# A change to a kernel

A Trainium2 kernel in Tile. Each change is traced through the code before it is run; then its result is given, and at the end why.

## The inputs

From the reference program:

~~~python
kernel_name = 'mk_flamingo_gated_d2_seqx_r4_af06a6'
~~~

The reference program's inputs, by name, type and shape:

~~~text
x: float32 [2, 1024, 256]
ctx_2048: float32 [2, 77, 512]
mask_BxS2_if0: int32 [2, 77]
g_xattn: float32 [2]
g_ffn: float32 [2]
L0_xattn_W_in: float32 [256, 256]
L0_xattn_b_in: float32 [256]
L0_xattn_g_res: float32 [256]
L0_xattn_g_init: float32 [512]
L0_ffn_Wr: float32 [256, 8]
L0_ffn_br: float32 [8]
L0_ffn_W1: float32 [8, 256, 1024]
L0_ffn_b1: float32 [8, 1024]
L0_ffn_W2: float32 [8, 1024, 256]
L0_ffn_b2: float32 [8, 256]
L1_xattn_w_qkv: float32 [768, 256]
L1_xattn_w_proj: float32 [256, 256]
L1_xattn_b_proj: float32 [256]
L1_ffn_gate_w: float32 [32, 256]
L1_ffn_w1: float32 [32, 256, 192]
L1_ffn_w3: float32 [32, 256, 192]
L1_ffn_w2: float32 [32, 192, 256]
L1_ffn_e_bias: float32 [32]
~~~

## The kernel

This version passes the check below. Parts that the changes do not touch are left out, as marked.

~~~python
import math
from contextlib import ExitStack
import numpy as np
import concourse.bacc as bacc
import concourse.bass as bass
import concourse.tile as tile
from concourse import bass_utils, mybir
from concourse.bass import ds
F32 = mybir.dt.float32
F16 = mybir.dt.float16
BF16 = mybir.dt.bfloat16
I32 = mybir.dt.int32
AF = mybir.ActivationFunctionType
ALU = mybir.AluOpType
AX = mybir.AxisListType
PSUM = bass.MemoryType.PSUM
DRAM = bass.MemoryType.DRAM
P = 128
D = 256
S = 1024
T = 2048
NT = T // P
NC2 = 77
REG = 2048
def row_words(k):
    return D + 3 * k
E0, K0, H0 = 8, 2, 1024
E1, K1, I1 = 32, 4, 192
W1N = 8 * I1 + 3 * D
NS0 = (T * K0 + E0 * (P - 1)) // P
NS1 = (T * K1 + E1 * (P - 1)) // P
BIG = float(1 << 18)
EPS = 1e-5
NH, HD = 16, 16
NKT = S // P + 1
VW = 17
CLIM = 800.0
KR, KW = 99, 100
C_ID, C_US, C_ONE, C_LTI, C_LMT = 0, 128, 256, 384, 512
C_J = C_LMT + NC2
C_P = C_J + 96
C_E = C_P + 1
C_EC = C_E + 32
C_BLK = C_EC + 1
C_N = C_BLK + 8
Q_WIN, Q_GR, Q_BIN, Q_GI, Q_BR, Q_G4, Q_EB, Q_BP, Q_WR, Q_GW, Q_N = (
    0, 512, 514, 770, 1026, 1034, 1038, 1070, 1326, 1342, 1406)
def make_consts():
    c = np.zeros((P, C_N), np.float32)
    i = np.arange(P)
    c[:, C_ID:C_ID + P] = np.eye(P)
    c[:, C_US:C_US + P] = i[:, None] < i[None, :]
    c[:, C_ONE:C_ONE + P] = 1.0
    c[:, C_LTI:C_LTI + P] = i[:, None] <= i[None, :]
    logp = -0.001
    dt = -math.log(-math.expm1(logp))
    a = math.exp(-dt)
    b = math.exp(logp)
    q = np.arange(NC2)
    d = q[None, :] - q[:, None]
    with np.errstate(over="ignore", under="ignore"):
        c[:NC2, C_LMT:C_LMT + NC2] = np.where(d >= 0, b * a ** np.maximum(d, 0).astype(np.float64), 0.0)
# ... lines 63 to 68 left out
def drain(g):
    for _ in g:
        pass
class Chain:
    def __init__(self, gens):
        self.gens = list(gens)
    def add(self, g):
        self.gens.append(g)
    def step(self):
        while self.gens:
# ... lines 79 to 81 left out
            except StopIteration:
                self.gens.pop(0)
# ... lines 84 to 87 left out
class Prog:
    def __init__(self, nc, tc, io, stop=None):
        self.nc, self.tc, self.io, self.stop = nc, tc, io, stop
    def rsqrt(self, pool, v, n):
# ... lines 92 to 96 left out
        nc.vector.tensor_scalar(y[:].bitcast(I32), t[:], -1.0, float(0x5F3759DF), ALU.mult, ALU.add)
# ... lines 98 to 102 left out
    def stats(self, pool, xs, mul, add):
        nc = self.nc
        n = len(xs)
        mv = pool.tile([P, n, 2], F32, tag="ln_mv", name="ln_mv")
        v = pool.tile([P, n], F32, tag="ln_v", name="ln_v")
        for i, x in enumerate(xs):
            st = pool.tile([P, 6], F32, tag="ln_st", name="ln_st")
            nc.vector.bn_stats(st[:], x)
            nc.vector.bn_aggr(mv[:, i, :], st[:])
        nc.vector.tensor_scalar(v[:], mv[:, :, 1], mul, add, ALU.mult, ALU.add)
        return mv, self.rsqrt(pool, v[:], n)
# ... lines 114 to 127 left out
    def split3(self, pool, dst, src, shape):
# ... lines 129 to 131 left out
        nc.vector.tensor_tensor(r[:], src, dst[0], ALU.subtract)
        nc.vector.tensor_copy(dst[1], r[:])
        nc.vector.tensor_tensor(dst[2], r[:], dst[1], ALU.subtract)
    def setup(self, cp):
        nc, io = self.nc, self.io
        self.x = cp.tile([P, NT, D], F32, name="xres")
        xv = io["x"].rearrange("b (i p) d -> p (b i) d", p=P)
        cst = cp.tile([P, C_N], F32, name="cst")
        par = cp.tile([P, Q_N], F32, name="par")
        self.cst, self.par = cst, par
# ... lines 142 to 151 stand in the diff
        self.pcol = cst[:, C_P:C_P + 1]
        idh = cp.tile([P, P], F16, name="idh")
        us16 = cp.tile([P, P], F16, name="us16")
        on16 = cp.tile([P, P], F16, name="on16")
        nc.vector.tensor_copy(idh[:], self.ident)
        nc.vector.tensor_copy(us16[:], cst[:, C_US:C_US + P])
        nc.vector.memset(on16[:], 1.0)
        self.idh, self.us16, self.on16 = idh, us16, on16
        self.idb = cp.tile([P, P], BF16, name="idb")
        nc.vector.tensor_copy(self.idb[:], self.ident)
# ... lines 162 to 171 stand in the diff
        pb = pp.tile([NC2, 512], F32, tag="pm", name="pb")
        nc.tensor.matmul(pb[:, 0:2], self.lti[:NC2, :NC2], mf[:], start=True, stop=True)
        bi = wp.tile([NC2, 2], F32, name="bi")
        ng = wp.tile([NC2, 2], F32, name="ng")
        nc.vector.tensor_scalar(bi[:], pb[:, 0:2], -1.0, None, ALU.add)
        nc.vector.tensor_scalar(ng[:], bi[:], 0.0, float(S), ALU.is_lt, ALU.mult)
        nc.vector.tensor_tensor(bi[:], bi[:], ng[:], ALU.add)
        io_t = wp.tile([NC2, S], F32, name="io_t")
        nc.gpsimd.iota(io_t[:], [[1, S]], base=0, channel_multiplier=0, allow_small_or_imprecise_dtypes=True)
        p1 = wp.tile([NC2, 1], F32, name="p1")
        nc.vector.tensor_scalar(p1[:], self.pcol[:NC2], 1.0, None, ALU.add)
        bt = wp.tile([NC2, D], F32, name="bt")
# ... lines 184 to 191 stand in the diff
            sq = wp.tile([NC2, 512], BF16, tag="sq", name="sq")
            nc.scalar.activation(sq[:], cx[:, b, :], AF.Square, accum_out=ss[:NC2, b:b + 1])
# ... lines 194 to 231 stand in the diff
        xt = wp.tile([P, 2, P], F32, tag="xt", name="xt", bufs=3)
# ... lines 233 to 241 stand in the diff
        E, K = R["E"], R["K"]
        tiles = list(range(4 * g, 4 * g + 4))
# ... lines 244 to 252 stand in the diff
            nc.scalar.copy(ph[:, 0:D], xn[:])
            nc.vector.tensor_tensor(ph[:, D:2 * D], xn[:], ph[:, 0:D], ALU.subtract)
            pt = pp.tile([P, 4, P], F16, tag=R["tags"][0], name="pth", bufs=R["tags"][2])
            for q in range(4):
                nc.tensor.transpose(pt[:, q, :], ph[:, P * q:P * q + P], self.idh[:])
            xt = wp.tile([P, 4, P], F16, tag="xth", name="xth", bufs=2)
            nc.scalar.copy(xt[:], pt[:])
            pg = pp.tile([P, 3, E], F32, tag=R["tags"][1], name="pg", bufs=R["tags"][3])
            for q in range(4):
                nc.tensor.matmul(pg[:], xt[:, q, :], R["w3"][:, q % 2, :, :], start=(q == 0), stop=(q == 3))
            nc.vector.tensor_reduce(L[:, j, :], pg[:].rearrange("p s e -> p e s"), AX.X, ALU.add)
            yield
        if R["kind"] == "softmax":
            sel = L
            nc.vector.tensor_tensor(L[:], L[:], R["bias"][:, None, :].to_broadcast([P, 4, E]), ALU.add)
        else:
            val = wp.tile([P, 4, E], F32, tag="val", name="val", bufs=R.get("one", 2))
            nc.scalar.activation(val[:], L[:], AF.Exp, scale=-1.0)
            nc.vector.tensor_scalar(val[:], val[:], 1.0, None, ALU.add)
            nc.vector.reciprocal(val[:], val[:])
            sel = wp.tile([P, 4, E], F32, tag="sel", name="sel", bufs=R.get("one", 2))
            nc.vector.tensor_tensor(sel[:], val[:], R["bias"][:, None, :].to_broadcast([P, 4, E]), ALU.add)
# ... lines 275 to 277 left out
        if R["kind"] == "softmax":
            val = wp.tile([P, 4, E], F32, tag="val", name="val", bufs=R.get("one", 2))
            nc.vector.tensor_tensor(val[:], sel[:], m8[:, :, 0:1].to_broadcast([P, 4, E]), ALU.subtract)
            nc.scalar.activation(val[:], val[:], AF.Exp)
        nc.vector.memset(m8[:, :, K:8], 3.0e38)
# ... lines 283 to 285 left out
        mk = R["mk"].tile([P, 4, E], F16, tag="mk", name="mk")
        nc.vector.tensor_scalar(mk[:], rep[:], -2.9e38, None, ALU.is_lt)
        yield
        w = R["mk"].tile([P, 4, E], F32, tag="w", name="w", bufs=4 if R["kind"] == "softmax" else 2)
        sm = wp.tile([P, 4], F32, tag="sm", name="sm")
        nc.vector.tensor_tensor(w[:], val[:], mk[:], ALU.mult)
        nc.vector.tensor_reduce(sm[:], w[:], AX.X, ALU.add)
        nc.vector.reciprocal(sm[:], sm[:])
        nc.vector.tensor_scalar(sm[:], sm[:], R["gate"], None, ALU.mult)
        nc.vector.tensor_tensor(w[:], w[:], sm[:, :, None].to_broadcast([P, 4, E]), ALU.mult)
        yield
        pr = pp.tile([P, 4, E], F32, tag=R["tags"][1], name="pr", bufs=R["tags"][3])
        for j in range(4):
            terms = [(self.us16, mk[:, j, :])] + [(self.on16, mk[:, q, :]) for q in range(j)]
            if g:
                terms.append((self.on16, R["cum"][:]))
# ... lines 302 to 304 left out
        nc.vector.tensor_tensor(pv[:], R["noff"][:, None, :].to_broadcast([P, 4, E]), pr[:], ALU.subtract)
        nc.vector.tensor_tensor(pv[:], pv[:], mk[:], ALU.mult)
        cs = R["mk"].tile([P, E], F16, tag="cum", name="cum")
        with nc.allow_low_precision("token counts of at most 16 per partition"):
            nc.vector.tensor_reduce(cs[:], mk[:].rearrange("p j e -> p e j"), AX.X, ALU.add)
# ... lines 310 to 316 left out
        ix = R["mk"].tile([P, 4, K], I32, tag="ix", name="ix")
# ... lines 318 to 340 left out
    def slot_rows(self, j, R, xg, wp, sc):
        nc = self.nc
        K = R["K"]
# ... lines 344 to 354 left out
    def prefill(self, R, zt):
        E = R["E"]
        n = row_words(R["K"])
        v = R["xd"][0:(E + 1) * REG, :].rearrange("(e r) c -> r e c", r=REG)
        self.nc.sync.dma_start(v[0:P], zt[:, None, 0:n].to_broadcast([P, E + 1, n]))
    def tables(self, R, cp, wp, pp):
        nc, cst = self.nc, self.cst
        E, NS = R["E"], R["NS"]
# ... lines 363 to 371 left out
        nc.vector.tensor_scalar(ti[:E], n[:E], float(P - 1), None, ALU.add)
# ... lines 373 to 378 left out
        nc.vector.tensor_tensor(te[:E, 1:2], te[:E, 0:1], tf[:E], ALU.subtract)
        oh = wp.tile([P, NS], F32, tag="t_oh", name="t_oh")
        o2 = wp.tile([P, NS], F32, tag="t_o2", name="t_o2")
        nc.vector.tensor_scalar(oh[:E], J[:E], te[:E, 1:2], None, ALU.is_ge)
        nc.vector.tensor_scalar(o2[:E], J[:E], te[:E, 0:1], None, ALU.is_ge)
        nc.vector.tensor_tensor(oh[:E], oh[:E], o2[:E], ALU.subtract)
        lh = wp.tile([P, 4, P], F32, tag="t_lh", name="t_lh")
        one = self.ones[:E]
        nc.vector.tensor_scalar(lh[:E, 0, :], one, cst[:E, C_EC:C_EC + 1], None, ALU.mult)
        nc.vector.tensor_scalar(lh[:E, 1, :], one, te[:E, 1:2], None, ALU.mult)
        nc.vector.tensor_scalar(lh[:E, 2, :], one, n[:E], None, ALU.mult)
        nc.vector.tensor_copy(lh[:E, 3, :], one)
        ps = pp.tile([P, 4, NS], F32, tag=R["tags"][1], name="ps", bufs=R["tags"][3])
        for q in range(4):
            nc.tensor.matmul(ps[:, q, :], lh[:E, q, :], oh[:E], start=True, stop=True)
        v = wp.tile([P, 4, NS], F32, tag="t_v", name="t_v")
        nc.vector.tensor_copy(v[:], ps[:])
        A, B, N, U = (v[:, q, :] for q in range(4))
        t128 = wp.tile([P, NS], F32, tag="t_t128", name="t_t128")
        w0 = wp.tile([P, NS], F32, tag="t_w0", name="t_w0")
        a = wp.tile([P, NS], F32, tag="t_a", name="t_a")
        nc.vector.tensor_tensor(t128[:], J, B, ALU.subtract)
        nc.vector.tensor_scalar(t128[:], t128[:], float(P), None, ALU.mult)
        nc.vector.tensor_scalar(w0[:], N, -float(P), 0.0, ALU.add, ALU.max)
        nc.vector.tensor_tensor(w0[:], w0[:], t128[:], ALU.min)
        nc.vector.tensor_scalar(a[:], U, -float(E * REG), float(E * REG), ALU.mult, ALU.add)
        nc.vector.tensor_tensor(a[:], a[:], A, ALU.add)
        nc.vector.tensor_tensor(a[:], a[:], w0[:], ALU.add)
        row = cp.tile([P, NS], I32, name=R["name"] + "row")
        nc.vector.tensor_copy(row[:], a[:])
        rowp = cp.tile([P, NS], F32, name=R["name"] + "rowp")
        nc.vector.tensor_scalar(rowp[:], a[:], self.pcol, None, ALU.add)
        ex = cp.tile([P, NS], I32, name=R["name"] + "ex")
        nc.vector.tensor_scalar(a[:], A, R["wmul"] / REG, None, ALU.mult)
        nc.vector.tensor_copy(ex[:], a[:])
        lo = wp.tile([P, NS], F32, tag="t_lo", name="t_lo")
        hi = wp.tile([P, NS], F32, tag="t_hi", name="t_hi")
        nc.vector.tensor_tensor(lo[:], t128[:], w0[:], ALU.subtract)
        nc.vector.tensor_tensor(hi[:], N, w0[:], ALU.subtract)
# ... lines 418 to 420 left out
        tr = cp.tile([P, NS], F32, name=R["name"] + "tr")
        nc.vector.tensor_scalar(a[:], J, float(P), float(T * R["K"]), ALU.mult, ALU.add)
# ... lines 423 to 425 left out
        R["tab"] = []
        for n, t in enumerate(R.get("vals", ())):
            pt = pp.tile([E, P], F32, tag=R["tags"][1], name="pt_v", bufs=R["tags"][3])
            nc.tensor.transpose(pt[:], t[:], self.ident)
            tt = wp.tile([E, P], F32, tag="t_tt", name="t_tt", bufs=2)
            nc.vector.tensor_copy(tt[:], pt[:])
            pt = pp.tile([P, NS], F32, tag=R["tags"][1], name="pt_w", bufs=R["tags"][3])
            nc.tensor.matmul(pt[:], tt[:], oh[:E], start=True, stop=True)
            o = cp.tile([P, NS], F32, name=R["name"] + f"tab{n}")
            nc.vector.tensor_copy(o[:], pt[:])
            R["tab"].append(o)
    def w0_prep(self, e, W, sp, pp):
        nc, io = self.nc, self.io
        wf = []
        for n, src in enumerate((io["W1"][e].rearrange("(k p) h -> p k h", p=P),
                                 io["W2"][e].rearrange("(c p) d -> p c d", p=P))):
            for h in range(2):
                t = sp.tile([P, 1024], F32, tag="wst", name="wst")
                if n == 0:
                    nc.sync.dma_start(t[:], src[:, h, :])
                else:
                    nc.sync.dma_start(t[:].rearrange("p (c d) -> p c d", c=4), src[:, 4 * h:4 * h + 4, :])
                wf.append(t)
        ss = W["small"].tile([P, 4], F32, tag="w_ss", name="w_ss")
        for q in range(4):
            jk = sp.tile([P, 1024], BF16, tag="wjk", name="wjk", bufs=1)
            nc.scalar.activation(jk[:], wf[q][:], AF.Square, accum_out=ss[:, q:q + 1])
        pt = pp.tile([P, 4], F32, tag="pw", name="pt_w", bufs=1)
        nc.tensor.matmul(pt[:, 0:1], self.ones, ss[:, 0:1], start=True, stop=False)
        nc.tensor.matmul(pt[:, 0:1], self.ones, ss[:, 1:2], start=False, stop=False)
        nc.tensor.matmul(pt[:, 0:1], self.ident[:E0, e:e + 1].to_broadcast([E0, P]), W["b1sq"][:], start=False, stop=True)
        nc.tensor.matmul(pt[:, 1:2], self.ones, ss[:, 2:3], start=True, stop=False)
        nc.tensor.matmul(pt[:, 1:2], self.ones, ss[:, 3:4], start=False, stop=True)
        s, si = self.scale_of(W["small"], pt[:, 0:2], 2)
        nc.vector.tensor_tensor(W["inv"][:, e:e + 1], si[:, 0:1], si[:, 1:2], ALU.mult)
        nc.vector.tensor_scalar(W["b1"][:, e, :], W["b1T"][:, :, e], s[:, 0:1], None, ALU.mult)
        w = W["w"]
        for q in range(4):
            sc = s[:, q // 2:q // 2 + 1]
            if q < 2:
                hl = sp.tile([P, 2, 1024], F16, tag="w1hl", name="w1hl", bufs=3)
                hi, lo = hl[:, 0, :], hl[:, 1, :]
                src = wf[q][:]
            else:
                v = w[:, e, 2048 * (q - 2):2048 * (q - 1)].rearrange("p (c s d) -> p c s d", c=4, s=2)
                hi, lo = v[:, :, 0, :], v[:, :, 1, :]
                src = wf[q][:].rearrange("p (c d) -> p c d", c=4)
            nc.scalar.activation(hi, src, AF.Identity, scale=sc)
            nc.vector.scalar_tensor_tensor(lo, src, sc, hi, ALU.mult, ALU.subtract)
            if q < 2:
                v = W["w1d"][P * e:P * e + P, :].rearrange("p (s k h) -> p s k h", s=2, k=2)
                nc.sync.dma_start(v[:, :, q, :], hl[:])
    def slot0_load(self, j, R, W, wp, pp):
        nc = self.nc
        ne = min(j + 1, E0)
        rr = nc.sync.value_load(R["row"][0:1, j:j + 1], min_val=0, max_val=E0 * REG)
        xg = wp.tile([P, row_words(R["K"])], I32, tag="xg", name="xg", bufs=4)
        nc.sync.dma_start(xg[:], R["xd"][ds(rr, P), :])
# ... lines 484 to 490 stand in the diff
        nc.scalar.copy(xt[:], pt[:])
        return dict(xg=xg, w1=w1, xt=xt)
    def slot0_up(self, j, c, R, W, wp, pp):
        nc = self.nc
        ne = min(j + 1, E0)
        w1, xt = c["w1"], c["xt"]
        rv = nc.vector.value_load(R["ex"][0:1, j:j + 1], min_val=0, max_val=ne - 1)
        ph = pp.tile([P, 8, P], F32, tag="ph", name="ph", bufs=2)
        tb = wp.tile([P, 8, P], F32, tag="tb", name="tb", bufs=2)
        hh = wp.tile([P, 8, P], F16, tag="hh", name="hh", bufs=2)
        hl = wp.tile([P, 8, P], F16, tag="hl", name="hl", bufs=2)
        bflat = W["b1"][:, 0:ne, :].rearrange("p e c -> p (e c)")
        for h in range(2):
            for m in range(4 * h, 4 * h + 4):
                n = 0
                for k in range(2):
                    for s, q in ((0, 0), (0, 1), (1, 0)):
                        o = 2048 * s + 1024 * k + P * m
                        nc.tensor.matmul(ph[:, m, :], w1[:, o:o + P], xt[:, 2 * q + k, :],
# ... lines 510 to 512 left out
            nc.vector.tensor_tensor(tb[:, sl, :], ph[:, sl, :],
                                    bflat[:, ds(rv * 8 + 4 * h, 4)][:, :, None].to_broadcast([P, 4, P]), ALU.add)
            nc.scalar.activation(hh[:, sl, :], tb[:, sl, :], AF.Relu)
            nc.vector.scalar_tensor_tensor(hl[:, sl, :], tb[:, sl, :], 0.0, hh[:, sl, :], ALU.max, ALU.subtract)
        sc, ix = self.slot_rows(j, R, c["xg"], wp, W["inv"][:, 0:ne][:, ds(rv, 1)])
        c.update(hh=hh, hl=hl, sc=sc, ix=ix)
    def slot0_down(self, j, c, R, W, wp, pp):
        nc = self.nc
        ne = min(j + 1, E0)
        hh, hl, sc = c["hh"], c["hl"], c["sc"]
        wflat = W["w"][:, 0:ne, :].rearrange("p e c -> p (e c)")
        rp = nc.tensor.value_load(R["ex"][0:1, j:j + 1], min_val=0, max_val=ne - 1)
        py = pp.tile([P, 2, D], F32, tag="py", name="py", bufs=2)
        for m in range(8):
            o = rp * 4096 + 512 * m
            nc.tensor.matmul(py[:].rearrange("p s d -> p (s d)"), hh[:, m, :], wflat[:, ds(o, 512)],
                             start=(m == 0), stop=False)
            nc.tensor.matmul(py[:, 0, :], hl[:, m, :], wflat[:, ds(o, 256)], start=False, stop=(m == 7))
        y = wp.tile([P, D], F32, tag="y", name="y", bufs=4)
        nc.scalar.activation(y[:], py[:, 0, :], AF.Identity, scale=sc)
        nc.vector.scalar_tensor_tensor(y[:], py[:, 1, :], sc, y[:], ALU.mult, ALU.add)
        self.y_out(R, c["ix"], y)
    def y_out(self, R, ix, y):
        nc, tc = self.nc, self.tc
        b = nc.gpsimd.indirect_dma_start(out=R["y"][:], out_offset=bass.IndirectOffsetOnAxis(ap=ix[:, 0:1], axis=0),
                                         in_=y[:], in_offset=None)
        if R["ysc"]:
            tc.declare_no_dep(b.ins, group=R["name"] + "y", reason="every row of the results has one writer")
        tc.add_to_no_dep_group(R["name"] + "y", b.ins)
        R["ysc"].append(b)
    def attn_weights(self, cp, wp, sp, pp, dp, tag):
        nc, io, par = self.nc, self.io, self.par
        def stage(name):
            return sp.tile([P, 1024], F32, tag="wst", name=name)
        cx = stage("cx0")
        cxv = cx[:].rearrange("p (b d) -> p b d", b=2)
        nc.gpsimd.memset(cx[:], 0.0)
        nc.sync.dma_start(cxv[:NC2], io["ctx"].rearrange("b p d -> p b d"))
        wpj = cp.tile([P, 2, D], F32, name="wproj")
        nc.sync.dma_start(wpj[:], io["w_projT"].rearrange("(k p) n -> p k n", p=P))
        nc.vector.tensor_scalar(wpj[:], wpj[:], self.tg[:, 1:2], None, ALU.mult)
        bp = cp.tile([P, D], F32, name="bproj")
        nc.vector.tensor_scalar(bp[:], par[:, Q_BP:Q_BP + D], self.tg[:, 1:2], None, ALU.mult)
        wf = []
# ... lines 557 to 566 left out
        pt = pp.tile([P, 512], F32, tag=tag, name="pt_q")
# ... lines 568 to 594 left out
        return dict(w=w, inv=si, wpj=wpj, bp=bp, kb=kb, V=[], qkh={}, qT={}, kT={}, o={}, cneg=[], qn=[],
                    qkd=dp.tile([2, 4, P, 8, 2, 64], F32, name="qkd"))
    def attn_setup(self, A, cp):
        nc = self.nc
        cx = cp.tile([P, 2, 2 * D], F32, name="cx1")
        nc.sync.dma_start(cx[:NC2], self.io["ctx"].rearrange("b p d -> p b d"))
        A["cx"] = cx
        for b in range(2):
# ... lines 603 to 609 left out
            A["cneg"].append(cp.tile([P, 8, NH], F32, name=f"cneg{b}"))
            A["qn"].append(cp.tile([P, 8, NH], F32, name=f"qn{b}"))
# ... lines 612 to 618 left out
    def attn_qkv(self, b, j, mv, r, A, wp, pp):
        nc = self.nc
        xn = wp.tile([P, D], F32, tag="xna", name="xna")
# ... lines 622 to 626 left out
        pt = pp.tile([P, 4, P], F16, tag="pa", name="pt_a")
        for q in range(4):
            nc.tensor.transpose(pt[:, q, :], xh[:, P * q:P * q + P], self.idh[:])
        xt = wp.tile([P, 4, P], F16, tag="xta", name="xta")
# ... lines 631 to 640 left out
        pv = pp.tile([P, D], F32, tag="pm", name="pv1", bufs=1)
# ... lines 642 to 665 left out
        t = wp.tile([P, 8, NH], I32, tag="bt", name="bt", bufs=1)
# ... lines 667 to 670 left out
        m = wp.tile([P, 1], F32, tag="bm", name="bm", bufs=1)
        nc.vector.tensor_reduce(m[:], a[:].rearrange("p a b -> p (a b)"), AX.X, ALU.max)
        pt = pp.tile([1, P], F32, tag="pa", name="pt_b")
# ... lines 674 to 679 left out
    def attn_split(self, b, hg, side, A, wp, pp, act=False):
        nc = self.nc
        n = 8 + side
        if side == 0:
            sp, dst = A["qsp"], A["qT"][b, hg]
        else:
            sp, dst = A["ksp"], A["kT"][b, hg]
# ... lines 687 to 712 left out
        if side == 0:
            c = A["cneg"][b][:, :, 4 * hg:4 * hg + 4]
            r1 = wp.tile([P, 8, 4], F32, tag="s3c", name="s3c")
# ... lines 716 to 733 left out
    def attn_max(self, b, A, ap, wp, pp):
        nc = self.nc
        for hg in range(4):
# ... lines 737 to 741 left out
            for t in range(8):
                mx = wp.tile([P, 4, 2], F32, tag="mx", name="mx")
                pc = pp.tile([P, 4, NC2], F32, tag="pm", name="pc_m", bufs=1)
# ... lines 745 to 782 left out
        pt = pp.tile([P, 4, 4, 32], F32, tag="pa", name="pt_o")
# ... lines 784 to 790 left out
    def attn_out(self, b, qb, t, A, wp, pp):
# ... lines 792 to 794 left out
        pt = pp.tile([P, 2, P], F32, tag="pa", name="pt_p")
# ... lines 796 to 799 left out
        py = pp.tile([P, D], F32, tag="pm", name="py_p", bufs=1)
# ... lines 801 to 805 left out
    def attention(self, A, W1, route):
        nc, tc = self.nc, self.tc
        with ExitStack() as st:
# ... lines 809 to 815 left out
            def proj(b):
                mv, r = self.stats(wp, [self.x[:, 8 * b + j, :] for j in range(8)], 1.0, EPS)
# ... lines 818 to 827 left out
            drain(proj(0))
            late = []
            for b in range(2):
# ... lines 831 to 834 left out
                drain(split(b, 0, 1, b == 0))
                drain(split(b, 0, 0, b == 0))
# ... lines 837 to 859 left out
    def w1_prep(self, e, W, sp, pp):
        nc, io = self.nc, self.io
        wf = sp.tile([P, 2, 2, I1], F32, tag="v_wf", name="v_wf")
# ... lines 863 to 868 left out
        hl = sp.tile([P, 2, 2, 2 * I1], F16, tag="v_hl", name="v_hl")
# ... lines 870 to 877 left out
        pt = pp.tile([P, 4], F32, tag="pm", name="pt_v", bufs=1)
# ... lines 879 to 895 left out
        nc, R = self.nc, self.R1
# ... lines 897 to 908 left out
        return dict(xg=xg)
    def slot1_xT(self, j, c, wp, pp):
        nc = self.nc
        xg = c["xg"]
        pt = pp.tile([P, 4, P], F16, tag="pt", name="pt", bufs=2)
        for q in range(4):
            nc.tensor.transpose(pt[:, q, :], xg[:, 64 * q:64 * q + 64].bitcast(F16), self.idh[:])
        xt = wp.tile([P, 4, P], F16, tag="xt", name="xt", bufs=3)
        nc.scalar.copy(xt[:], pt[:])
        c["xt"] = xt
    def slot1_up(self, j, c, R, W, wp, pp):
        nc = self.nc
        ne = min(j + 1, E1)
        xt = c["xt"]
# ... lines 923 to 941 left out
        sc, ix = self.slot_rows(j, R, c["xg"], wp, inv2)
        c.update(a=a, sc=sc, ix=ix)
    def slot1_aT(self, j, c, wp, pp):
        nc = self.nc
        a = c["a"]
        pt = pp.tile([P, 2, 2, P], F16, tag="pa", name="pt_a", bufs=2)
# ... lines 948 to 950 left out
        at = wp.tile([P, 2, 2, P], F16, tag="aT", name="aT")
        nc.vector.tensor_copy(at[:], pt[:])
        c["at"] = at
    def slot1_down(self, j, c, R, W, wp, pp):
        nc = self.nc
        ne = min(j + 1, E1)
        at, r = c["at"], c["r"] + 8 * I1
        wv = W["w"][:, 0:ne, :].rearrange("p e c -> p (e c)")
        py = pp.tile([P, D], F32, tag="py", name="py", bufs=2)
        for n, (s, h, m) in enumerate(((0, 0, 0), (1, 0, 0), (0, 0, 1), (0, 1, 2), (1, 1, 2))):
            nc.tensor.matmul(py[:], at[:, s, h, :], wv[:, ds(r + m * D, D)], start=(n == 0), stop=(n == 4))
        y = wp.tile([P, D], F32, tag="y", name="y", bufs=4)
        nc.scalar.activation(y[:], py[:], AF.Copy, scale=c["sc"])
        self.y_out(R, c["ix"], y)
    def moe1(self, R, W):
        nc, tc = self.nc, self.tc
        with ExitStack() as st:
            mp = st.enter_context(tc.tile_pool(name="m1", bufs=1))
            pp = st.enter_context(tc.tile_pool(name="m1p", bufs=2, space=PSUM))
            R["tags"] = ("pt", "py", 2, 2)
            R["vals"] = W["vals"][1:]
            with ExitStack() as s2:
                self.tables(R, mp, s2.enter_context(tc.tile_pool(name="tab1", bufs=1)), pp)
            wp = st.enter_context(tc.tile_pool(name="m1w", bufs=2))
            W["w"] = mp.tile([P, E1, W1N], F16, name="w1r")
            st.enter_context(tc.manual_schedule(engines={mybir.EngineType.SP}))
            def weights(e):
                if e < E1:
# ... lines 979 to 981 left out
            ctx = {}
            for t in range(NS1 + 5):
                weights(t + 4)
                if t < NS1:
                    ctx[t] = self.slot1_load(t, R, W, wp, pp)
                if 0 <= t - 1 < NS1:
                    self.slot1_xT(t - 1, ctx[t - 1], wp, pp)
                if 0 <= t - 2 < NS1:
                    self.slot1_up(t - 2, ctx[t - 2], R, W, wp, pp)
                if 0 <= t - 4 < NS1:
                    self.slot1_aT(t - 4, ctx[t - 4], wp, pp)
                if 0 <= t - 5 < NS1:
                    self.slot1_down(t - 5, ctx.pop(t - 5), R, W, wp, pp)
        with ExitStack() as st:
            wp = st.enter_context(tc.tile_pool(name="c1w", bufs=4))
            yv = R["y"][0:T * K1, :].rearrange("(i p k) d -> p i k d", p=P, k=K1)
            ov = self.io["out"].rearrange("b (i p) d -> p (b i) d", p=P)
            for i in range(NT):
                yt = wp.tile([P, K1, D], F32, tag="yt", name="yt")
                nc.sync.dma_start(yt[:], yv[:, i])
                nc.vector.tensor_tensor(yt[:, 0:2, :], yt[:, 0:2, :], yt[:, 2:4, :], ALU.add)
                nc.gpsimd.tensor_tensor(yt[:, 0, :], yt[:, 0, :], yt[:, 1, :], ALU.add)
                nc.vector.tensor_tensor(yt[:, 0, :], self.x[:, i, :], yt[:, 0, :], ALU.add)
                nc.scalar.dma_start(ov[:, i, :], yt[:, 0, :])
    def run(self):
        nc, tc, io = self.nc, self.tc, self.io
        with ExitStack() as top:
            cp = top.enter_context(tc.tile_pool(name="cp", bufs=1))
            dp = top.enter_context(tc.tile_pool(name="dp", bufs=1, space=DRAM))
# ... lines 1011 to 1017 stand in the diff
            R1["mk"] = top.enter_context(tc.tile_pool(name="mk1", bufs=2))
            self.R1 = R1
            W1 = dict(wd=dp.tile([P * E1, W1N], F16, name="w1wd"))
            W1["vals"] = [None] + [cp.tile([P, E1], F32, name=f"v1_{n}") for n in range(3)]
            A = self.moe0(cp, dp, zt)
            if self.stop == "x2":
                self.dump()
                return
            self.attention(A, W1, lambda g, wp, pp: self.router(g, R1, wp, pp))
            if self.stop == "x3":
                self.dump()
                return
            self.moe1(R1, W1)
    def dump(self):
        ov = self.io["out"].rearrange("b (i p) d -> p (b i) d", p=P)
        for g in range(4):
            self.nc.sync.dma_start(ov[:, 4 * g:4 * g + 4, :], self.x[:, 4 * g:4 * g + 4, :])
    def moe0(self, cp, dp, zt):
        nc, tc, io, cst = self.nc, self.tc, self.io, self.cst
        with ExitStack() as st:
# ... lines 1038 to 1044 stand in the diff
            W = dict(small=sm)
            W["w"] = mp.tile([P, E0, 4096], F16, name="wall0")
            W["w1d"] = dp.tile([P * E0, 4096], F16, name="w1d")
            W["inv"] = mp.tile([P, E0], F32, name="inv0")
# ... lines 1049 to 1061 stand in the diff
                R["w3"] = w3
# ... lines 1063 to 1093 stand in the diff
                ctx = {}
                for t in range(NS0 + 2):
                    j = t - 2
                    if t < NS0:
                        ctx[t] = self.slot0_load(t, R, W, wp, pp)
                    if 1 <= t <= NS0:
# ... lines 1100 to 1106 stand in the diff
                        i = j - 8
                        pw = pp.tile([P, 512], F32, tag="py", name="pw")
                        nc.tensor.transpose(pw[:E0, :P], R["w"][i // 4][:, i % 4, :], self.ident)
                        wt = wp.tile([E0, P], F32, tag="wt", name="wt")
                        nc.scalar.copy(wt[:], pw[:E0, :P])
                        pb2 = pp.tile([P, 512], F32, tag="py", name="pb2")
                        nc.tensor.matmul(pb2[:, :D], wt[:], b2[:], start=True, stop=True)
                        nc.vector.tensor_tensor(self.x[:, i, :], self.x[:, i, :], pb2[:, :D], ALU.add)
            with ExitStack() as s2:
                wp = s2.enter_context(tc.tile_pool(name="c0w", bufs=4))
                yv = R["y"][0:T * K0, :].rearrange("(i p k) d -> p i k d", p=P, k=K0)
                for i in range(NT):
                    yt = wp.tile([P, K0, D], F32, tag="yt", name="yt")
                    nc.sync.dma_start(yt[:], yv[:, i])
                    nc.vector.tensor_tensor(yt[:, 0, :], yt[:, 0, :], yt[:, 1, :], ALU.add)
                    nc.vector.tensor_tensor(self.x[:, i, :], self.x[:, i, :], yt[:, 0, :], ALU.add)
        return A
NAMES = dict(x="x", ctx="ctx_2048", W1="L0_ffn_W1", b1="L0_ffn_b1", W2="L0_ffn_W2", b2="L0_ffn_b2",
             w1="L1_ffn_w1", w3="L1_ffn_w3", w2="L1_ffn_w2")
def host_arrays(inputs):
    inp = {k: np.asarray(v) for k, v in inputs.items()}
    a = {k: np.ascontiguousarray(inp[v]) for k, v in NAMES.items()}
    a["mask"] = np.ascontiguousarray(inp["mask_BxS2_if0"].T)
    a["w_qkvT"] = np.ascontiguousarray(inp["L1_xattn_w_qkv"].T)
    a["w_projT"] = np.ascontiguousarray(inp["L1_xattn_w_proj"].T)
    def halves(w):
        return w.reshape(2, P, -1).transpose(1, 0, 2).reshape(P, -1)
    def rows(v):
        return np.broadcast_to(v[None, :], (P, v.shape[0]))
    a["par"] = np.ascontiguousarray(np.concatenate([
        halves(inp["L0_xattn_W_in"].T), inp["L0_xattn_g_res"].reshape(2, P).T, rows(inp["L0_xattn_b_in"]),
        rows(inp["L0_xattn_g_init"][:D]), rows(inp["L0_ffn_br"]), rows(inp["g_xattn"]), rows(inp["g_ffn"]),
        rows(inp["L1_ffn_e_bias"]), rows(inp["L1_xattn_b_proj"]), halves(inp["L0_ffn_Wr"]),
        halves(inp["L1_ffn_gate_w"].T)], axis=1))
    a["cst"] = make_consts()
    return a
def build(arrays, stop=None):
    nc = bacc.Bacc("TRN2", target_bir_lowering=False, num_devices=1)
    io = {k: nc.dram_tensor(k, v.shape, mybir.dt.from_np(v.dtype), kind="ExternalInput").ap()
          for k, v in arrays.items()}
    io["out"] = nc.dram_tensor("out", (2, S, D), F32, kind="ExternalOutput").ap()
    with tile.TileContext(nc) as tc:
        Prog(nc, tc, io, stop).run()
    nc.compile()
    return nc
# ... lines 1152 to 1155 left out
~~~

## The check

Each version is built for the chip and then run in the instruction-level simulator with its race detector on. The run must end, and the outputs must be finite and agree with the reference within bounds. A version can fail by a data race, a semaphore race, a deadlock, NaN or inf, wrong values, a read of memory that it has not written, or a refusal by the build. The simulator fills memory that was never written with NaN and refuses most reads of bytes that still belong to an earlier tile. Tile gives a tile its slot at its first write; tiles of one tag take their slots in the order in which the code first writes them, while other ready work may be reordered; a deadlock over slots is found when the kernel is built.

## Change 1, to the kernel above

~~~diff
--- before.py
+++ after.py
@@ -142,10 +142,9 @@
         self.mi = cp.tile([NC2, 2], I32, name="mi")
         nc.sync.dma_start(self.mi[:], io["mask"])
         nc.sync.dma_start(cst[:], io["cst"])
-        nc.sync.dma_start(self.x[:, 0:4, :], xv[:, 0:4, :])
         nc.sync.dma_start(par[:], io["par"])
-        for g in range(1, 4):
-            nc.sync.dma_start(self.x[:, 4 * g:4 * g + 4, :], xv[:, 4 * g:4 * g + 4, :])
+        for g in range(4):
+            nc.scalar.dma_start(self.x[:, 4 * g:4 * g + 4, :], xv[:, 4 * g:4 * g + 4, :])
         self.ident = cst[:, C_ID:C_ID + P]
         self.ones = cst[:, C_ONE:C_ONE + P]
         self.lti = cst[:, C_LTI:C_LTI + P]
@@ -162,10 +161,10 @@
         tg = cp.tile([P, 4], F32, name="tg")
         nc.scalar.activation(tg[:], par[:, Q_G4:Q_G4 + 4], AF.Tanh)
         self.tg = tg
-    def depool(self, cp, wp, pp):
+    def depool_common(self, cp, wp, pp):
         nc, cst, par = self.nc, self.cst, self.par
         cx = wp.tile([NC2, 2, 512], F32, name="cx")
-        nc.scalar.dma_start(cx[:], self.io["ctx"].rearrange("b p d -> p b d"))
+        nc.sync.dma_start(cx[:], self.io["ctx"].rearrange("b p d -> p b d"))
         tg0 = self.tg[:, 0:1]
         mf = wp.tile([NC2, 2], F32, name="mf")
         nc.vector.tensor_copy(mf[:], self.mi[:])
@@ -184,8 +183,8 @@
         nc.vector.tensor_scalar(bt[:], par[:NC2, Q_BIN:Q_BIN + D], tg0[:NC2], None, ALU.mult)
         self.win = cp.tile([P, 2, D], F32, name="win")
         for k in range(2):
-            nc.vector.tensor_scalar(self.win[:, k, :], par[:, Q_WIN + D * k:Q_WIN + D * k + D],
-                                    par[:, Q_GR + k:Q_GR + k + 1], None, ALU.mult)
+            nc.scalar.activation(self.win[:, k, :], par[:, Q_WIN + D * k:Q_WIN + D * k + D], AF.Copy,
+                                 scale=par[:, Q_GR + k:Q_GR + k + 1])
         ss = wp.tile([P, 2], F32, name="ss")
         nc.vector.memset(ss[:], 1.0)
         for b in range(2):
@@ -194,38 +193,44 @@
         nc.vector.tensor_scalar(ss[:], ss[:], 1.0 / 512, EPS, ALU.mult, ALU.add)
         r = self.rsqrt(wp, ss[:], 2)
         self.oh, self.dep = [], []
-        for b in range(2):
-            hit = wp.tile([NC2, S], F16, tag="hit", name="hit")
-            nc.vector.tensor_scalar(hit[:], io_t[:], bi[:, b:b + 1], None, ALU.is_equal)
-            bm = wp.tile([NC2, S], F32, tag="bm", name="bm")
-            for h in range(2):
-                pc = pp.tile([NC2, 512], F32, tag="pm", name="pc")
-                nc.tensor.matmul(pc[:], self.on16[:NC2, :NC2], hit[:, 512 * h:512 * h + 512], start=True, stop=True)
-                nc.scalar.activation(bm[:, 512 * h:512 * h + 512], pc[:], AF.Sign)
-            cu = bm
-            nc.vector.tensor_tensor_scan(cu[:], bm[:], bm[:], 0.0, ALU.add, ALU.bypass)
-            nc.vector.tensor_scalar(cu[:], cu[:], 1.0, float(NC2), ALU.max, ALU.min)
-            oh = cp.tile([NC2, S], F32, name=f"oh{b}")
-            nc.vector.tensor_scalar(oh[:], cu[:], p1[:], None, ALU.is_equal)
-            self.oh.append(oh)
-            hp = wp.tile([NC2, D], F32, tag="hp", name="hp")
-            nc.vector.scalar_tensor_tensor(hp[:], cx[:, b, 0:D], r[:NC2, b:b + 1], par[:NC2, Q_GI:Q_GI + D],
-                                           ALU.mult, ALU.mult)
-            pd = pp.tile([NC2, 512], F32, tag="pm", name="pd")
-            nc.tensor.matmul(pd[:, :D], cst[:NC2, C_LMT:C_LMT + NC2], hp[:], start=True, stop=True)
-            dep = cp.tile([NC2, D], F32, name=f"dep{b}")
-            nc.vector.scalar_tensor_tensor(dep[:], pd[:, :D], tg0[:NC2], bt[:], ALU.mult, ALU.add)
-            self.dep.append(dep)
+        return dict(cx=cx, bi=bi, io_t=io_t, p1=p1, bt=bt, r=r)
+    def depool(self, b, C, cp, wp, pp):
+        nc, cst, par = self.nc, self.cst, self.par
+        tg0 = self.tg[:, 0:1]
+        hit = wp.tile([NC2, S], F16, tag="hit", name="hit")
+        nc.vector.tensor_scalar(hit[:], C["io_t"][:], C["bi"][:, b:b + 1], None, ALU.is_equal)
+        bm = wp.tile([NC2, S], F32, tag="bm", name="bm")
+        for h in range(2):
+            pc = pp.tile([NC2, 512], F32, tag="pm", name="pc")
+            nc.tensor.matmul(pc[:], self.on16[:NC2, :NC2], hit[:, 512 * h:512 * h + 512], start=True, stop=True)
+            nc.scalar.activation(bm[:, 512 * h:512 * h + 512], pc[:], AF.Sign)
+        nc.vector.tensor_tensor_scan(bm[:], bm[:], bm[:], 0.0, ALU.add, ALU.bypass)
+        nc.vector.tensor_scalar(bm[:], bm[:], 1.0, float(NC2), ALU.max, ALU.min)
+        oh = cp.tile([NC2, S], F32, name=f"oh{b}")
+        nc.vector.tensor_scalar(oh[:], bm[:], C["p1"][:], None, ALU.is_equal)
+        self.oh.append(oh)
+        hp = wp.tile([NC2, D], F32, tag="hp", name="hp")
+        nc.vector.scalar_tensor_tensor(hp[:], C["cx"][:, b, 0:D], C["r"][:NC2, b:b + 1], par[:NC2, Q_GI:Q_GI + D],
+                                       ALU.mult, ALU.mult)
+        pd = pp.tile([NC2, 512], F32, tag="pm", name="pd")
+        nc.tensor.matmul(pd[:, :D], cst[:NC2, C_LMT:C_LMT + NC2], hp[:], start=True, stop=True)
+        dep = cp.tile([NC2, D], F32, name=f"dep{b}")
+        nc.vector.scalar_tensor_tensor(dep[:], pd[:, :D], tg0[:NC2], C["bt"][:], ALU.mult, ALU.add)
+        self.dep.append(dep)
+    def shift_scale(self, pool, mv, r, n, tag):
+        nb = pool.tile([P, n], F32, tag=tag, name=tag, bufs=4)
+        self.nc.vector.scalar_tensor_tensor(nb[:], mv[:, :, 0], -1.0, r, ALU.mult, ALU.mult)
+        return nb
     def layer0_stats(self, tiles, wp):
         nc = self.nc
         mv, r = self.stats(wp, [self.x[:, i, :] for i in tiles], 1.0 + EPS, EPS * EPS)
-        rt = wp.tile([P, len(tiles)], F32, tag="rt", name="rt")
+        rt = wp.tile([P, len(tiles)], F32, tag="rt", name="rt", bufs=4)
         nc.vector.tensor_scalar(rt[:], r[:], self.tg[:, 0:1], None, ALU.mult)
-        return mv, rt
-    def layer0(self, i, mv, rt, j, wp, pp):
+        return self.shift_scale(wp, mv, rt[:], len(tiles), "nb0"), rt
+    def layer0(self, i, nb, rt, j, wp, pp):
         nc = self.nc
         xn = wp.tile([P, D], F32, tag="xn", name="xn", bufs=3)
-        nc.vector.tensor_scalar(xn[:], self.x[:, i, :], mv[:, j, 0:1], rt[:, j:j + 1], ALU.subtract, ALU.mult)
+        nc.scalar.activation(xn[:], self.x[:, i, :], AF.Identity, bias=nb[:, j:j + 1], scale=rt[:, j:j + 1])
         pt = pp.tile([P, 2, P], F32, tag="pt", name="pt")
         for k in range(2):
             nc.tensor.transpose(pt[:, k, :], xn[:, P * k:P * k + P], self.ident)
@@ -233,9 +238,9 @@
         nc.scalar.copy(xt[:], pt[:])
         py = pp.tile([P, D], F32, tag="py", name="py")
         b, c = i // 8, (i % 8) * P
-        nc.tensor.matmul(py[:], self.oh[b][:, c:c + P], self.dep[b][:], start=True, stop=False)
         for k in range(2):
-            nc.tensor.matmul(py[:], xt[:, k, :], self.win[:, k, :], start=False, stop=(k == 1))
+            nc.tensor.matmul(py[:], xt[:, k, :], self.win[:, k, :], start=(k == 0), stop=False)
+        nc.tensor.matmul(py[:], self.oh[b][:, c:c + P], self.dep[b][:], start=False, stop=True)
         nc.vector.tensor_tensor(self.x[:, i, :], self.x[:, i, :], py[:], ALU.add)
     def router(self, g, R, wp, pp):
         nc, tc = self.nc, self.tc
@@ -244,9 +249,13 @@
         mv, r = self.stats(wp, [self.x[:, i, :] for i in tiles], 1.0, EPS)
         pay = []
         L = wp.tile([P, 4, E], F32, tag="L", name="L")
+        nb = self.shift_scale(wp, mv, r[:], 4, "nb2") if R["act"] else None
         for j, i in enumerate(tiles):
             xn = wp.tile([P, D], F32, tag="xn2", name="xn2", bufs=R["nxn"])
-            nc.vector.tensor_scalar(xn[:], self.x[:, i, :], mv[:, j, 0:1], r[:, j:j + 1], ALU.subtract, ALU.mult)
+            if R["act"]:
+                nc.scalar.activation(xn[:], self.x[:, i, :], AF.Identity, bias=nb[:, j:j + 1], scale=r[:, j:j + 1])
+            else:
+                nc.vector.tensor_scalar(xn[:], self.x[:, i, :], mv[:, j, 0:1], r[:, j:j + 1], ALU.subtract, ALU.mult)
             pl = R["pay"].tile([P, row_words(K)], I32, tag=R["name"] + "pay", name="pay", bufs=R["npay"])
             ph = pl[:, 0:D].bitcast(F16)
             pay.append(pl)
@@ -484,7 +493,7 @@
         r1 = nc.sync.value_load(R["ex"][0:1, j:j + 1], min_val=0, max_val=ne - 1)
         w1 = wp.tile([P, 4096], F16, tag="w1s", name="w1s", bufs=3)
         nc.sync.dma_start(w1[:], W["w1d"][0:P * ne, :][ds(r1 * P, P), :])
-        pt = pp.tile([P, 4, P], F16, tag="pt", name="pt", bufs=2)
+        pt = pp.tile([P, 4, P], F16, tag="pt", name="pt", bufs=1)
         for q in range(4):
             nc.tensor.transpose(pt[:, q, :], xg[:, 64 * q:64 * q + 64].bitcast(F16), self.idh[:])
         xt = wp.tile([P, 4, P], F16, tag="xt", name="xt", bufs=3)
@@ -1011,7 +1020,7 @@
             self.setup(cp)
             zt = cp.tile([P, row_words(K1)], I32, name="zt")
             nc.gpsimd.memset(zt[:], 0)
-            R1 = dict(name="r1", E=E1, K=K1, NS=NS1, kind="sigmoid", gate=self.tg[:, 3:4], wmul=W1N, npay=4, nxn=2, one=1,
+            R1 = dict(name="r1", E=E1, K=K1, NS=NS1, kind="sigmoid", gate=self.tg[:, 3:4], wmul=W1N, npay=4, nxn=2, one=1, act=False,
                       tags=("pa", "pm", 2, 1), sc=[], ysc=[], w=[], bias=self.par[:, Q_EB:Q_EB + E1])
             R1["xd"] = dp.tile([(E1 + 1) * REG, row_words(K1)], I32, name="xd1")
             R1["y"] = dp.tile([T * K1 + NS1 * P, D], F32, name="y1")
@@ -1038,7 +1047,7 @@
             mp = st.enter_context(tc.tile_pool(name="m0", bufs=1))
             sm = st.enter_context(tc.tile_pool(name="m0s", bufs=2))
             sp = st.enter_context(tc.tile_pool(name="m0w", bufs=6))
-            R = dict(name="r0", E=E0, K=K0, NS=NS0, kind="softmax", gate=self.tg[:, 2:3], wmul=1, tags=("pth", "pm", 1, 2), sc=[], ysc=[], w=[], npay=12, nxn=4, wdw=row_words(K0))
+            R = dict(name="r0", E=E0, K=K0, NS=NS0, kind="softmax", gate=self.tg[:, 2:3], wmul=1, tags=("pth", "pm", 1, 2), sc=[], ysc=[], w=[], npay=12, nxn=4, act=True, wdw=row_words(K0))
             R["xd"] = dp.tile([(E0 + 1) * REG, row_words(K0)], I32, name="xd0")
             R["y"] = dp.tile([T * K0 + NS0 * P, D], F32, name="y0")
             R["mk"] = st.enter_context(tc.tile_pool(name="mk0", bufs=2))
@@ -1049,13 +1058,24 @@
             W["b1"] = mp.tile([P, E0, 8], F32, name="b1tab")
             W["b1T"] = mp.tile([P, 8, E0], F32, name="b1T")
             W["b1sq"] = mp.tile([E0, 1], F32, name="b1sq")
+            W["pp"] = st.enter_context(tc.tile_pool(name="m0p", bufs=1, space=PSUM))
+            st.enter_context(tc.manual_schedule(engines={mybir.EngineType.SP}))
             with ExitStack() as s2:
                 w1p = s2.enter_context(tc.tile_pool(name="l0c", bufs=1))
                 pp = s2.enter_context(tc.tile_pool(name="l0p", bufs=2, space=PSUM))
-                tp = s2.enter_context(ExitStack())
-                tw = tp.enter_context(tc.tile_pool(name="l0t", bufs=1))
-                self.depool(w1p, tw, pp)
-                self.prefill(R, zt)
+                R["pay"] = s2.enter_context(tc.tile_pool(name="pay0", bufs=12))
+                wp = s2.enter_context(tc.tile_pool(name="l0w", bufs=3))
+                tbp = s2.enter_context(tc.tile_pool(name="tab0", bufs=1))
+                tw = s2.enter_context(tc.tile_pool(name="l0t", bufs=1))
+                C = self.depool_common(w1p, tw, pp)
+                b1 = sp.tile([E0, H0], F32, tag="wst", name="b1r")
+                nc.sync.dma_start(b1[:], io["b1"])
+                b2 = mp.tile([E0, D], F32, name="b2r")
+                nc.sync.dma_start(b2[:], io["b2"])
+                st0 = [self.layer0_stats(range(0, 4), wp)]
+                self.depool(0, C, w1p, tw, pp)
+                st0.append(self.layer0_stats(range(4, 8), wp))
+                self.depool(1, C, w1p, tw, pp)
                 w3 = mp.tile([P, 2, 3, E0], BF16, name="wr3")
                 self.split3(tw, [w3[:, :, q, :] for q in range(3)],
                             self.par[:, Q_WR:Q_WR + 2 * E0].rearrange("p (k e) -> p k e", k=2), [P, 2, E0])
@@ -1063,31 +1083,24 @@
                 R["bias"] = self.par[:, Q_BR:Q_BR + E0]
                 R["noff"] = mp.tile([P, E0], F32, name="noff0")
                 nc.vector.tensor_scalar(R["noff"][:], cst[:, C_E:C_E + E0], -1.0, BIG, ALU.mult, ALU.add)
-                b1 = sp.tile([E0, H0], F32, tag="wst", name="b1r")
-                nc.sync.dma_start(b1[:], io["b1"])
-                b2 = mp.tile([E0, D], F32, name="b2r")
-                nc.sync.dma_start(b2[:], io["b2"])
+                for g in range(5):
+                    if 1 <= g < 3:
+                        st0.append(self.layer0_stats(range(4 * g + 4, 4 * g + 8), wp))
+                    for i in range(4 * g, min(4 * g + 4, NT)):
+                        self.layer0(i, *st0[g], i % 4, wp, pp)
+                    if g:
+                        drain(self.router(g - 1, R, wp, pp))
+                self.tables(R, mp, tbp, pp)
                 b1j = sp.tile([E0, H0], BF16, tag="wjk", name="b1j", bufs=1)
                 nc.scalar.activation(b1j[:], b1[:], AF.Square, accum_out=W["b1sq"][:])
-                pb = pp.tile([P, 8, E0], F32, tag="pm", name="pb1")
+                pb = W["pp"].tile([P, 8, E0], F32, tag="pw", name="pb1")
                 for c in range(8):
                     nc.tensor.transpose(pb[:, c, :], b1[:, P * c:P * c + P], self.ident[:E0, :E0])
                 nc.vector.tensor_copy(W["b1T"][:], pb[:])
-                tp.close()
-                R["pay"] = s2.enter_context(tc.tile_pool(name="pay0", bufs=12))
-                wp = s2.enter_context(tc.tile_pool(name="l0w", bufs=3))
-                tbp = s2.enter_context(tc.tile_pool(name="tab0", bufs=1))
-                st = {}
-                for h in range(2):
-                    st[h] = self.layer0_stats(range(8 * h, 8 * h + 8), wp)
-                for g in range(5):
-                    for i in range(4 * g, min(4 * g + 4, NT)):
-                        self.layer0(i, *st[i // 8], i % 8, wp, pp)
-                    if g:
-                        drain(self.router(g - 1, R, wp, pp))
-                        self.w0_prep(2 * g - 2, W, sp, pp)
-                        self.w0_prep(2 * g - 1, W, sp, pp)
-                self.tables(R, mp, tbp, pp)
+                for e in range(E0):
+                    self.w0_prep(e, W, sp, W["pp"])
+                    if e == 0:
+                        self.prefill(R, zt)
             with ExitStack() as s2:
                 wp = s2.enter_context(tc.tile_pool(name="s0w", bufs=2))
                 pp = s2.enter_context(tc.tile_pool(name="s0p", bufs=2, space=PSUM))
@@ -1100,7 +1113,7 @@
                         self.slot0_up(t - 1, ctx[t - 1], R, W, wp, pp)
                     if j >= 0:
                         self.slot0_down(j, ctx.pop(j), R, W, wp, pp)
-                    if t == 6:
+                    if t == 9:
                         A = self.attn_weights(cp, wp, sp, pp, dp, "py")
                         self.prefill(self.R1, zt)
                     if 8 <= j < 8 + NT:
~~~

### Trace

1. The hunks in order.
 - `setup`: the loads of `self.x` go from the sync queue to the scalar queue, four tile groups in a loop.
 - `depool` splits into `depool_common` and `depool(b, C, ...)`; the `cx` load goes to sync, and `self.win` is now scaled by ScalarE.
 - `layer0_stats`, `layer0`: `nb0` and `rt` with `bufs=4`; the normalisation becomes an activation with bias; the `oh`/`dep` matmul moves last in its group.
 - `router`: the same under `R["act"]`, with tag `nb2`.
 - `slot0_load`: PSUM tag `pt` goes from two buffers to one.
 - `R1`, `R`: key `act`.
 - `moe0`: PSUM pool `m0p`, manual schedule of SP, `l0t` kept open, `b1`/`b2` loads earlier, four stats groups, every `w0_prep` after `tables`, and `self.prefill(R, zt)` moved after `w0_prep(0)`.
 - Slot loop: `attn_weights` and the R1 prefill at `t == 9` instead of 6.

2. Do the moved x loads lose a producer? Group g writes `self.x[:, 4g:4g+4, :]`, exactly the tiles that stats group g reads, under the same name. Tile makes the waits. For g = 0..3 all 16 tiles are loaded. This closes.

3. Is every name of the split depool present? `C` carries `cx, bi, io_t, p1, bt, r`. `depool` reads those plus `self.on16`, `self.tg`, `cst` and `par`. `mf`, `ng` and `sq` stay in the common part. In-place work on `bm` is what `cu = bm` already named. `self.oh` gets entry 0, then entry 1, both before the first `layer0`. `l0t` has one buffer for `hit`, `bm` and `hp`; the b=1 tiles wait for the b=0 readers, all traced earlier. No cycle there.

4. Is the bias form right? `nb` is `-mean * rt`, shape [P, n] from `mv[:, :, 0]`, and the activation gives `rt*x - mean*rt`. That equals the former `(x - mean) * rt`. The Trainium skill's ScalarE page gives `func(scale * in + bias)` with per-partition [128,1] pointer operands, so both slices are legal SBUF operands. The `win` copy with a pointer scale computes the same product. In the router, `r[:]` takes the place of `rt`.

5. Stats groups by hand: `st0` has entries 0 and 1 before the loop. g=0 uses entry 0; g=1 appends tiles 8..11 and uses entry 1; g=2 appends tiles 12..15 and uses entry 2; g=3 uses entry 3; g=4 has an empty range. Four `nb0` and four `rt` tiles are alive at most, with four slots each. Index `i % 4` fits. `layer0` overwrites only its own x tile, after that tile's stats. This closes.

6. Matmul group in `layer0`: k=0 has `start=True`, k=1 has neither flag set, and `oh` has `stop=True`. All three cover the full [P, D] output, so each sum accumulates on the first write. The order of the terms changes only rounding.

7. PSUM banks. First phase: `pm`, `pt` and `py` at 2 each, `pth` 1, and `pw` 1 in `m0p`: 8. Slot phase: `pt` 1, `ph` is 8*128*4 = 4096 bytes or 2 banks, times 2 = 4, `py` 2, `pw` 1: 8. The reduced `pt` is what makes room for the surviving `pw`. The one `pt` slot is freed by `nc.scalar.copy(xt[:], pt[:])` in the same load, so it cannot deadlock.

8. `wst` slots: `b1` takes one of six. `w0_prep(0)` takes four, and `w0_prep(1)` needs one new, then the slot of `b1`, whose square and transposes precede it, then slots of expert 0, whose casts do not wait on later SP loads. SP in code order therefore advances. The `w1d` stores wait on casts of their own expert only.

9. SBUF growth from `l0t` is `cx` 4096 + `io_t` 4096 + `hit` 2048 + `bm` 4096 + `bt`, `hp` and `sq` at 1024 each, plus small tiles, near 18 KiB. The large known tiles are `wall0` 65536, `xres` 16384, the `wst`, `w1hl` and `wjk` set 38912, `pay0` 12576, `oh` 8192, `cst` and `par` near 8.5 KB. With working tiles the estimate stays below 208 KiB. Some tiles are left out, so the exact total cannot be formed.

10. What does `prefill` write? `v = xd[0:(E+1)*REG].rearrange("(e r) c -> r e c", r=REG)` and `v[0:P]` from `zt`: rows e*2048 .. e*2048+127 for e = 0..8, all 262 words, zeros. For expert 0 that is rows 0..127, for expert 1 rows 2048..2175, and so on.

11. Do tokens live in those rows? `moe0` forms `noff = BIG - C_E`, and the router then `noff - pr`, with `pr` built from `us16` (strictly earlier tokens) and the running counts. The first token of an expert therefore has rank 0. On the reading side `tables` gives `row = A + min(max(N-128, 0), t128)`, with A from `C_EC`. For an expert with N = 512 and first slot t128 = 0, `row` = A + 0: the slot reads A..A+127. The constants' lines for `C_E` and `C_EC` are left out, but `A * wmul/REG` as expert number fixes A = e*2048. The first tokens of each expert are thus in precisely the rows that the prefill clears.

12. Are the scatters traced before the new prefill? Lines 318 to 340, at the end of `router`, are left out; they hold the use of `ix` and `pay`. The `pay0` pool belongs to the `s2` block, and all four routers are drained in the g loop, ahead of `self.tables`. `prefill` now comes at `e == 0` of the later loop, and nothing afterwards refills the rows before `ctx[t] = self.slot0_load(...)`. Formerly the prefill stood before the routers and supplied only padding.

13. Could the scheduler still place it first? SP is in code order, behind the `w1d` store of expert 0 and its loads. Tile orders a later write of `xd` behind earlier writes of the same bytes, and the slot loads behind the prefill. Whether a no-dependency group of the scatters weakens that edge is in the left-out lines; the one printed, for `y`, exempts its members from each other only. The overwrite is the traced order.

14. Consequence. With 4096 assignments over 8 experts, up to 128 rows of each are cleared, with their destination and weight words. A slot reading zeros has no destination of its tokens; the body of `slot_rows` is left out, but `rowp` and `tr` point to a match against the row number, with a spare row past T*K otherwise. Either way the destinations of those tokens are lost. `R["y"]` has no prefill, so rows such as the first tokens' stay as the simulator's NaN. Then `nc.sync.dma_start(yt[:], yv[:, i])` reads all T*K0 rows. A finite wrong answer would need those y rows to be written by someone, and only `y_out` writes them.

15. The move to `t == 9`: NS0 = (4096 + 1016)//128 = 39, and the loop runs to t = 40, so 9 is reached. R1 is prefilled before its routers in `attention`, the right order.

16. Weighing: the space, bank, slot and operand checks close. The late prefill of `xd0` is met on every schedule that honours dependencies and loses the first 128 tokens of each expert. The expected first sign is NaN from unwritten `y0` rows; a race over `xd0`, or a report as an unwritten read, is the lesser possibility.

Verdict before the run: it produces NaN or inf (chance of passing: 4 in 100).

### Result

The version produced NaN or inf.

~~~text
NonfiniteError: y0_102 has 65280 nan elements, 99.609375%
~~~

## Trying a fix

Steps 10 to 14 found this fault. The `y0_102` message fits one `yt` read of P * K0 * D = 65536 elements: 65280 NaN elements are 255 of its 256 rows. The repair must trace `self.prefill(R, zt)` before every router; behind the `b2` load, SP's earlier loads keep their place.

~~~diff
--- before.py
+++ after.py
@@ -1073,4 +1073,5 @@
                 b2 = mp.tile([E0, D], F32, name="b2r")
                 nc.sync.dma_start(b2[:], io["b2"])
+                self.prefill(R, zt)
                 st0 = [self.layer0_stats(range(0, 4), wp)]
                 self.depool(0, C, w1p, tw, pp)
@@ -1100,6 +1101,4 @@
                 for e in range(E0):
                     self.w0_prep(e, W, sp, W["pp"])
-                    if e == 0:
-                        self.prefill(R, zt)
             with ExitStack() as s2:
                 wp = s2.enter_context(tc.tile_pool(name="s0w", bufs=2))
~~~

The zeros are now written before the first router's rows, as in the passing version, so they serve only as padding and each expert keeps its first 128 tokens. The call needs only `zt`, whose memset is traced earlier, so SP in code order can pass it. No tile or bank is added. What remains is a fault hidden behind the NaN, in the slot loop or attention; that does not look likely. Chance of passing: 88 in 100.

The patched version passed the check.

The run confirms that tracing `self.prefill(R, zt)` before the routers is enough; no second fault showed in the simulator, though the patched version was not run on a chip. It cures the fault: the zeros are padding again. It gives up only the late place of this fill, which SP now issues ahead of the expert weight loads. That the NaN message came from a `yt` read remains an inference, and no run tested the other hunks alone.

## Why change 1 failed

A default fill must precede the data that it underlies. The rule comes from the code: `v[0:P]` covers the rows where each expert's first tokens lie. Before the change, the prefill stood right after `self.depool`, ahead of all routers. Tile keeps the traced order and cannot mend it. A chip would lose those results too, with stale bytes in place of the simulator's NaN (not run).

The trace in hindsight. The forecast was right, and by the real cause: steps 10 to 12 decided it, with step 14 carrying the loss to unwritten `y0` rows. Step 14 guessed at "a spare row past T*K otherwise" from left-out lines; the single written row suggests instead that cleared rows aim at row 0, but this stays unproved. Steps 12 and 13 also leaned on the left-out scatter lines. The failing run shows the NaN, and the pass of the patched version, which moves only this fill, ties it to the place of the fill. That pass also bears out that the version fits and builds, which step 9 could only estimate, but it does not give the exact SBUF total. The trace named no second fault, and none showed.

To carry over. When a fill of default rows moves in a kernel that later scatters data over them, check that it is still traced before the first scatter: dependency tracking enforces the order as written, even when that order erases the data.
